# A change to a kernel

A Trainium2 kernel in raw Bass. Each change is traced through the code before it is run; then its result is given, and at the end why.

## The inputs

The reference program's inputs, by name, type and shape:

~~~text
x: float32 [32, 64, 256]
ctx_2048: float32 [32, 64, 256]
mask_BxS2_bk0: bool [32, 64]
g_xattn: float32 [2]
g_ffn: float32 [2]
L0_xattn_Wh: float32 [2, 128, 128]
L0_xattn_wg_w: float32 [256, 256]
L0_xattn_wo_w: float32 [256, 256]
L0_xattn_gn_gamma: float32 [256]
L0_xattn_gn_beta: float32 [256]
L0_ffn_gate_w: float32 [32, 256]
L0_ffn_bias_corr: float32 [32]
L0_ffn_up_w: float32 [32, 128, 256]
L0_ffn_down_w: float32 [32, 256, 128]
L0_ffn_shared_up_w: float32 [512, 256]
L0_ffn_shared_down_w: float32 [256, 512]
L1_ffn_w_gate: float32 [1024, 256]
L1_ffn_w_up: float32 [1024, 256]
L1_ffn_w_down: float32 [256, 1024]
L1_ffn_ln_weight: float32 [1024]
~~~

## The kernel

This version passes the check below. Parts that the changes do not touch are left out, as marked.

~~~python
from contextlib import ExitStack
import concourse.bass as bass
import numpy as np
from concourse import mybir
F32 = mybir.dt.float32
F16 = mybir.dt.float16
BF16 = mybir.dt.bfloat16
U32 = mybir.dt.uint32
I32 = mybir.dt.int32
U8 = mybir.dt.uint8
ALU = mybir.AluOpType
ACT = mybir.ActivationFunctionType
AX = mybir.AxisListType
P = 128
B, S, D = 32, 64, 256
T = B * S
NT = T // P
NP = NT // 2
K = D // P
H, HD = 2, 128
E, G, TOPG, TOPK, CAP = 32, 8, 4, 4, 128
HS = 512
NHS = HS // P
I = 1024
NI = I // P
NG = E // 2
ROUTE_SCALE = 2.5
GN_EPS, LN_EPS, RMS_EPS, Q_EPS = 1e-3, 1e-5, 1e-6, 1e-5
ROUND = 1.5 * 2.0 ** 23
NEG = -1.6e31
SM_SCALE = 1.0 / 16.0
RA, RA_MASK = 29, 22
RB = 17
class Item:
    def __init__(self, c, j=None):
        self.c, self.j, self.slot = c, j, c % 2
    def at(self, per=1, plus=0):
        if self.j is None:
            return self.c * per + plus
        assert self.c * per + plus >= 0
        return self.j * (2 * per) + (self.c * per + plus)
    def below(self, n):
        return self.j is None and self.c < n
def run_steps(eng, n, stages):
    top = max(lag for lag, _ in stages)
    first = top + 2
    turns = max(0, (n - first) // 2)
    def step(t):
        for lag, stage in stages:
            if 0 <= t - lag < n:
                stage(Item(t - lag), (t - lag) % 2)
    for t in range(first):
        step(t)
    if turns:
        with eng.Fori(0, turns) as j:
            for k in range(2):
                for lag, stage in stages:
                    stage(Item(first + k - lag, j), (first + k - lag) % 2)
    for t in range(first + 2 * turns, n + top):
        step(t)
def slot_free(done, i, per=1):
    return [] if i.below(2) else [(done, i.at(per, -per))]
def free(done, i, per=1, plus=0):
    return [] if i.below(1) else [(done, i.at(per, plus))]
def landed(i, s):
    return i.at(8, 16 - 8 * s)
def landed_before(done, i, s):
    return [] if i.below(2) else [(done, i.at(8, -8 * s))]
def build(nc, a, out):
    with ExitStack() as ctx:
        def sb(name, shape, dt=F32):
            return ctx.enter_context(nc.sbuf_tensor(name, shape, dt))
        def sem(name):
            return ctx.enter_context(nc.semaphore(name))
        psum = ctx.enter_context(nc.psum_tensor("psum", [P, 8, 512], F32))
        xn_dram = nc.dram_tensor("xn_dram", (T, D), F32, kind="Internal").ap()
        ye_dram = nc.dram_tensor("ye_dram", (E * CAP, D), F32, kind="Internal").ap()
# ... lines 78 to 103 left out
        q_w = sb("q_w", [P, 3, K * I], BF16)
# ... lines 105 to 132 left out
        rh = sb("rh", [P, 2, NHS * 2 * P])
        cring = rh[:, :, 0:K * 2 * P].rearrange("p s (k t) -> p s k t", k=K)
# ... lines 135 to 139 left out
        sc = sb("sc", [P, 2, E])
# ... lines 141 to 187 left out
        xqT = rh[:, 0, 4 * P:8 * P].bitcast(BF16).rearrange("p (s k t) -> p s k t", s=2, k=K)
# ... lines 189 to 205 left out
        c_cr = [sem(f"ctxT_ring_in{i}") for i in range(2)]
# ... lines 207 to 220 left out
        v1, vc1 = sem("values"), sem("values_copied")
        s1 = sem("scores1")
        am, at, bd = sem("a_matrix"), sem("a_transposed"), sem("a_blocks")
# ... lines 224 to 230 left out
        ra, pos2, rb, ix2, ia2 = sem("route_a"), sem("positions"), sem("route_b"), sem("slots_ready"), sem("slots_added")
# ... lines 232 to 235 left out
        yst = [sem(f"ye_stored{i}") for i in range(2)]
        gin = [[sem(f"rows_gathered{i}_{r}") for r in range(2)] for i in range(2)]
        c4, rs4, xn4 = sem("combined"), sem("x2_rstd"), sem("x2_normed")
        t4, xT4, sc4, mx4, ex4 = sem("x2_transposed"), sem("x2T_copied"), sem("scores4"), sem("scores_max"), sem("exp_done")
        pt4, pc4, ro4, x34 = sem("p_transposed"), sem("pT_copied"), sem("read_out"), sem("x3_stats")
        rs5, qa5, q5, t5, qT5 = sem("x3_rstd"), sem("x3_absmax"), sem("x3_quant"), sem("xq_transposed"), sem("xqT_copied")
        gu, sl, hd, ssd = sem("gate_up"), sem("silu_done"), sem("h_done"), sem("h_sumsq")
        hwd, hqd = sem("hw_done"), sem("h_quant")
        ht, hc, dwn, fo = sem("hq_transposed"), sem("hqT_copied"), sem("down_ready"), sem("x4_ready")
        wq_a, wq_s, wq_r, wq_g = sem("w_abs"), sem("w_total"), sem("w_scale"), sem("w_quant")
        mask_in, mk = sem("mask_in"), sem("mask_ready")
        ost = [sem(f"out_stored{i}") for i in range(2)]
        wait_values = {e.engine: [e.alloc_register(f"wait_value{n}") for n in range(4)]
                       for e in (nc.scalar, nc.vector, nc.gpsimd)}
        def hold(eng, *waits):
            waits = [(s, v) for s, v in waits if not isinstance(v, int) or v > 0]
            if eng.engine in wait_values and any(not isinstance(v, int) for _, v in waits):
                regs = iter(wait_values[eng.engine])
                values = []
                for _, v in waits:
                    if not isinstance(v, int):
                        reg = next(regs)
                        eng.reg_mov(reg, v)
                        v = reg
                    values.append(v)
                eng.wait_ge(half_ok, 1)
                waits = [(s, v) for (s, _), v in zip(waits, values)]
            for s, v in waits:
                eng.wait_ge(s, v)
        def tiles(i, n=2):
            return bass.ds(i.at(2), n)
        def tok(i):
            return bass.ds(i.at(2 * P), 2 * P)
        def xt(i, t):
            return x_all[:, bass.ds(i.at(2, t), 1), :].rearrange("p a d -> p (a d)")
        def bank(b, *shape):
            v = psum[:, b, :]
            if len(shape) == 2:
                return v.rearrange("p (a b) -> p a b", a=shape[0])
            return v
        block = ctx.enter_context(nc.Block())
        @block.sync
        def _(sp):
            for name, t in (("whT", whT), ("wh", wh)):
                sp.dma_start(t[:, :, :], a[name]).then_inc(c_in, 16)
            sp.dma_start(ident[:, :], a["c_ident"]).then_inc(c_in, 16)
            sp.dma_start(dn[:, :, :], a["c_dn"]).then_inc(c_in, 16)
            xv = a["x"].rearrange("(n p) d -> p n d", p=P)
            cv = a["ctx"].rearrange("(n p) d -> p n d", p=P)
            ctv = a["ctxT"].rearrange("(k p) t -> p k t", p=P)
            for i in range(2):
                sp.dma_start(x_all[:, tiles(Item(i)), :], xv[:, tiles(Item(i)), :]).then_inc(c_x[i], 16)
                sp.dma_start(cring[:, i, :, :], ctv[:, :, tok(Item(i))]).then_inc(c_cr[i], 16)
            with sp.Fori(0, (NP - 2) // 2) as j:
                for k in range(2):
                    i = Item(2 + k, j)
                    hold(sp, (c_x[k], i.at(8, -8 * k)))
                    sp.dma_start(x_all[:, tiles(i), :], xv[:, tiles(i), :]).then_inc(c_x[k], 16)
                    hold(sp, (s1, i.at(1, -1)))
                    sp.dma_start(cring[:, k, :, :], ctv[:, :, tok(i)]).then_inc(c_cr[k], 16)
            for name, t in (("wg", wg), ("wo", wo), ("gateT", gateT), ("shup", shup), ("shdn", shdn), ("gnp", gnp)):
                sp.dma_start(t[:, :, :], a[name]).then_inc(c_w2, 16)
            for name, t in (("c_tri", tri), ("c_iota_c", iota_c), ("c_iota_e", iota_e), ("c_tokid", tokid)):
                sp.dma_start(t[:, :], a[name]).then_inc(c_w2, 16)
            sp.dma_start(biasc[:, :], a["bias"].to_broadcast([P, E])).then_inc(c_w2, 16)
            sp.dma_start(upT[:, :, :, :], a["upT"]).then_inc(c_w3, 16)
            sp.dma_start(dnT[:, :, :], a["dnT"]).then_inc(c_w3, 16)
            sp.dma_start(ctx_all[:, :, :], cv).then_inc(c_ctx, 16)
            sp.dma_start(ctxT_all[:, :, :], ctv).then_inc(c_ctx, 16)
            xnv = xn_dram.rearrange("(n p) d -> p n d", p=P)
            def store_xn(i, s):
                hold(sp, (xn2, i.at(2, 2)))
                sp.dma_start(xnv[:, tiles(i), :], xn[:, s, :, :]).then_inc(xnst[s], 16)
            run_steps(sp, NP - 1, [(0, store_xn)])
            sp.wait_ge(o2, NP)
            sp.wait_ge(w2, NP)
            for n, name in enumerate(("w_gate", "w_up", "w_down")):
                sp.dma_start(wraw[:, n, :], a[name]).then_inc(c_w4, 16)
            store_xn(Item(NP - 1), (NP - 1) % 2)
            yev = ye_dram.rearrange("(e c) d -> c e d", c=CAP)
            def store_ye(i, s):
                hold(sp, (yc3, i.at(1, 1)))
                sp.dma_start(yev[:, tiles(i), :], yr[:, s, :, :]).then_inc(yst[s], 16)
            run_steps(sp, NG, [(0, store_ye)])
            sp.wait_ge(yc3, NG)
            sp.dma_start(lnw, a["lnw"].to_broadcast([P, I])).then_inc(c_lnw, 16)
            ov = out.rearrange("(n p) d -> p n d", p=P)
            def store_out(i, s):
                hold(sp, (fo, i.at(2, 2)))
                sp.dma_start(ov[:, tiles(i), :], x_all[:, tiles(i), :]).then_inc(ost[s], 16)
            run_steps(sp, NP, [(0, store_out)])
            for s in range(2):
                sp.wait_ge(ost[s], 16 * NP // 2)
        @block.gpsimd
        def _(pl):
# ... lines 331 to 347 left out
            def rstd(stats, val, mvb, veb, rsb, eps, done):
                def stage(i, s):
                    hold(pl, (stats, val(i)))
                    pl.tensor_scalar(veb[:, s, :], mvb[:, s, :, 1], eps, None, ALU.add).then_inc(done, 1)
                    hold(pl, (done, i.at(2, 1)))
                    pl.tensor_tensor(rsb[:, s, :], veb[:, s, :], mhalf[:, 0:2], ALU.pow).then_inc(done, 1)
                return stage
            run_steps(pl, NP, [(0, rstd(st1, lambda i: i.at(4, 4), mv, ve, rs, LN_EPS, rs1))])
            def square_shared(i, s):
                hold(pl, (rl2, i.at(1, 1)))
                pl.tensor_tensor(rh[:, s, :], rh[:, s, :], rh[:, s, :], ALU.mult).then_inc(sq2, 1)
# ... lines 359 to 386 left out
                def stage(i, s):
                    if part == 0:
                        hold(pl, *slot_free(c4, i, 12))
                        pl.tensor_copy(rix[:, s, :], dst_all[:, tiles(i), :].rearrange("p t k -> p (t k)"))\
                          .then_inc(rixs, 1)
                        hold(pl, (rixs, i.at(1, 1)))
                    for r in range(2 * part, 2 * part + 2):
                        pl.indirect_dma_start(
                            out=gath[:, s, r, :], out_offset=None, in_=ye_dram[:, :],
                            in_offset=bass.IndirectOffsetOnAxis(ap=rix[:, s, r:r + 1], axis=0),
                            bounds_check=E * CAP - 1, oob_is_err=False).then_inc(gin[s][r // TOPK], 16)
                return stage
            def read_weight(i, s):
                hold(pl, (ex4, i.at(1, 1)))
                pl.tensor_scalar(prt[:, s, :], smx[:, s, :], NEG / 2, tg[:, 1:2], ALU.is_gt, ALU.mult).then_inc(rws, 1)
                pl.tensor_tensor(prec[:, s, :], psumr[:, s, :], mone[:, :], ALU.pow).then_inc(rws, 1)
                hold(pl, (rws, i.at(3, 2)))
                pl.tensor_tensor(prt[:, s, :], prt[:, s, :], prec[:, s, :], ALU.mult).then_inc(rws, 1)
            def x_scale(i, s):
                hold(pl, (qa5, i.at(3, 3)), *slot_free(hd, i, 2))
                pl.tensor_scalar(qc[:, s, :], amx[:, s, :], Q_EPS, 1.0 / 127.0, ALU.max, ALU.mult).then_inc(xsc, 1)
                hold(pl, (xsc, i.at(4, 1)))
                pl.tensor_tensor(qs[:, s, :], qc[:, s, :], mone[:, :], ALU.pow).then_inc(xsc, 1)
                pl.tensor_scalar(cgs[:, s, :], qc[:, s, :], wmean[:, 0:1], None, ALU.mult).then_inc(xsc, 1)
                pl.tensor_scalar(cus[:, s, :], qc[:, s, :], wmean[:, 1:2], None, ALU.mult).then_inc(xsc, 1)
            def h_scale(t):
                def stage(i, s):
                    def step(n):
                        hold(pl, (hss[t], i.at(6, n)))
                    hold(pl, (ssd, i.at(2, t + 1)), (hwd, i.at(4, 2 * t + 2)), *free(fo, i, 2, t - 1))
                    pl.tensor_scalar(msq[:, t, :], sst[:, t, :], 1.0 / I, RMS_EPS, ALU.mult, ALU.add)\
                      .then_inc(hss[t], 1)
                    step(1)
                    pl.tensor_tensor(rq[:, t, :], msq[:, t, :], mhalf[:, 0:1], ALU.pow).then_inc(hss[t], 1)
                    step(2)
                    pl.tensor_scalar(hs1[:, t, 0:1], ham[:, t, :], rq[:, t, :], Q_EPS, ALU.mult, ALU.max)\
                      .then_inc(hss[t], 1)
                    step(3)
                    pl.tensor_tensor(hs1[:, t, 1:2], hs1[:, t, 0:1], mone[:, 0:1], ALU.pow).then_inc(hss[t], 1)
                    step(4)
                    pl.tensor_scalar(hs1[:, t, 2:3], hs1[:, t, 1:2], rq[:, t, :], 127.0, ALU.mult, ALU.mult).then_inc(hss[t], 1)
                    pl.tensor_tensor(hs1[:, t, 3:4], hs1[:, t, 0:1], wdown[:, :], ALU.mult).then_inc(hss[t], 1)
# ... lines 429 to 433 left out
                (0, rows(2)), (0, rows(3)), (2, h_scale(0)), (1, read_weight), (2, h_scale(1)),
                (1, rstd(x34, lambda i: i.at(6, 6), mvx, vex, rsx, LN_EPS, rs5)), (1, x_scale)])
        @block.scalar
        def _(act):
            def copy_to(dst_ap, src, done, func=ACT.Copy, **kw):
                return act.activation(dst_ap, src, func, **kw).then_inc(done, 1)
            act.wait_ge(gates_in, 16)
            act.activation(tg[:, :], gates[:, :], ACT.Tanh).then_inc(tg_ok, 1)
            act.wait_ge(gram_ps, 1)
            act.activation(gram[:, :, :], bank(0)[:, 0:H * HD].rearrange("p (h e) -> p h e", h=H), ACT.Copy)\
               .then_inc(gram_sb, 1)
            def p1_v(i, s):
                hold(act, (v1, i.at(1, 1)))
                copy_to(v_all[:, tiles(i), :], bank(1, 2, D), vc1)
            def p1_t(i, s):
                hold(act, (t1, i.at(1, 1)))
                copy_to(xhT_all[:, :, tok(i)], bank(2, K, 2 * P), xhT1)
            run_steps(act, NP, [(0, p1_t), (1, p1_v)])
            def affine(i, s):
                hold(act, (zt2, i.at(1, 1)), *slot_free(wy2, i))
                for k in range(K):
                    ins = act.activation(tr[:, s, k, :], bank(2, K, 2 * P)[:, k, :], ACT.Identity,
                                         scale=gnp[:, 0, k:k + 1], bias=gnp[:, 1, k:k + 1])
                ins.then_inc(aff, 1)
            def copy_xnT(i, s):
                hold(act, (t2, i.at(1, 1)), *slot_free(su2, i))
                copy_to(xnT[:, s, :, :], bank(2, K, 2 * P), xnT2)
            def tanh_logits(i, s):
                hold(act, (lg2, i.at(1, 1)), *free(ra, i, RA))
                copy_to(lgt[:, :], bank(5)[:, 0:2 * E], lt2, ACT.Tanh, scale=0.5)
            def relu_shared(i, s):
                hold(act, (su2, i.at(1, 1)), *slot_free(sd2, i))
                copy_to(rh[:, s, :].rearrange("p (b n) -> p b n", b=2), psum[:, 6:8, :], rl2, ACT.Relu)
            act.wait_ge(c_w2, 16 * 11)
            run_steps(act, NP, [(0, affine), (1, copy_xnT), (1, tanh_logits), (1, relu_shared)])
            def copy_xeT(i, s):
                hold(act, (t3, i.at(1, 1)), *slot_free(u3, i))
                copy_to(xeT[:, s, :, :], bank(2, K, 2 * P), xeT3)
            def square_h(i, s):
                hold(act, (ht3, i.at(1, 1)), *slot_free(yd3, i))
                copy_to(h2T[:, s, 0, :], bank(4)[:, 0:2 * P], h23, ACT.Square)
            act.wait_ge(c_w4, 48)
            for n in range(3):
                act.activation(q_w[:, n, :], wraw[:, n, :], ACT.Abs, accum_out=wabs[:, n:n + 1]).then_inc(wq_a, 1)
            run_steps(act, NG, [(0, copy_xeT), (1, square_h)])
            def copy_x2T(i, s):
                hold(act, (t4, i.at(1, 1)), *slot_free(sc4, i))
                copy_to(xnT[:, s, :, :], bank(4, K, 2 * P), xT4)
            def exps(i, s):
                hold(act, (mx4, i.at(2, 2)), *slot_free(pt4, i))
                for t in range(2):
                    ins = act.activation(pexp[:, s, t, :], bank(5)[:, t * P:(t + 1) * P], ACT.Exp, scale=SM_SCALE,
                                         bias=nmx[:, s, t:t + 1], accum_out=psumr[:, s, t:t + 1])
                ins.then_inc(ex4, 1)
            def copy_pT(i, s):
                hold(act, (pt4, i.at(1, 1)), *slot_free(ro4, i))
                copy_to(pT[:, s, :], bank(4)[:, 0:2 * P], pc4)
            def copy_xqT(i, s):
                hold(act, (t5, i.at(1, 1)), *slot_free(gu, i, 2))
                copy_to(xqT[:, s, :, :], bank(4, K, 2 * P), qT5, ACT.Identity, bias=mround[:, :])
            def silu(t):
                def stage(i, s):
                    hold(act, (gu, i.at(2, t + 1)), *free(hd, i, 2, t - 1))
                    act.activation(sg[:, t, :].rearrange("p (b n) -> p b n", b=2), psum[:, 0:2, :], ACT.Silu,
                                   scale=cgs[:, s, t:t + 1]).then_inc(sl, 1)
                return stage
            def sumsq(t):
                def stage(i, s):
                    hold(act, (hd, i.at(2, t + 1)), *([] if i.below(1) and t == 0 else [(ssd, i.at(2, t))]),
                         *free(hss[t], i, 6, -5))
                    act.activation(sqj, hh[:, t, :], ACT.Square, accum_out=sst[:, t, :]).then_inc(ssd, 1)
                return stage
            def copy_hqT(t, b):
                def stage(i, s):
                    hold(act, (ht, i.at(4, 2 * t + b + 1)), *free(dwn, i, 2, t - 1))
                    copy_to(hqT[:, t, b * 512:(b + 1) * 512], bank(7), hc, ACT.Identity, bias=mround[:, :])
                return stage
            def load_table(func, n):
                def stage(i, s):
                    if not (i.below(1) and n == 0):
                        hold(act, (tbl, i.at(2, n)))
                    act.activation(table[:, :], mround[:, :], func).then_inc(tbl, 1)
                return stage
            run_steps(act, NP, [
                (1, copy_xqT), (1, silu(0)), (1, sumsq(0)), (0, copy_x2T), (1, silu(1)), (1, load_table(ACT.Exp, 0)),
                (0, exps), (2, copy_hqT(1, 0)), (2, copy_hqT(1, 1)), (1, sumsq(1)), (0, copy_pT),
                (1, copy_hqT(0, 0)), (1, copy_hqT(0, 1)), (1, load_table(ACT.Silu, 1))])
        @block.tensor
        def _(pe):
            def mm_(o, l, r, first=True, last=True):
                return pe.matmul(o, l, r, start=first, stop=last, skip_group_check=True)
            pe.wait_ge(half_ok, 4)
# ... lines 526 to 529 left out
            for h in range(H):
                mm_(bank(3)[0:S, h * S:(h + 1) * S], bda[:, h, 0:S], bda[:, h, 0:S], h == 0, False)
            def p1_v(i, s):
                n16 = landed(i, s)
                hold(pe, (c_cr[s], n16), *free(vc1, i))
                for t in range(2):
                    for h in range(H):
                        ins = mm_(bank(1, 2, D)[:, t, h * HD:(h + 1) * HD],
                                  cring[:, s, h, t * P:(t + 1) * P], wh[:, h, :])
                ins.then_inc(v1, 1)
            def p1_t(i, s):
                hold(pe, (xh1, i.at(2, 2)), *free(xhT1, i))
                for t in range(2):
                    for k in range(K):
                        ins = pe.transpose(bank(2, K, 2 * P)[:, k, t * P:(t + 1) * P],
                                           xn[:, s, t, k * P:(k + 1) * P], ident[:, :])
                ins.then_inc(t1, 1)
            def p1_p(i, s):
                hold(pe, (xhT1, i.at(1, 1)), *free(ptc1, i))
                for h in range(H):
                    ins = mm_(bank(0, H, 2 * P)[:, h, :], gram[:, h, :], xhT_all[:, h, tok(i)])
                ins.then_inc(pt1, 1)
            def p1_s(i, s):
                hold(pe, (ptc1, i.at(1, 1)))
                for b in range(4):
                    for h in range(H):
                        ins = mm_(bank(3)[0:S, h * S:(h + 1) * S], ptr[:, s, h, b * S:(b + 1) * S],
                                  cring[:, s, h, b * S:(b + 1) * S], False, False)
                ins.then_inc(s1, 1)
# ... lines 559 to 564 left out
            def p2_o(i, s):
                hold(pe, *free(z2, i, 2))
                for h in range(H):
                    ins = mm_(bank(0, 2, D)[:, :, h * HD:(h + 1) * HD], bda[:, h, :],
                              v_all[:, tiles(i), h * HD:(h + 1) * HD])
                ins.then_inc(o2, 1)
            def p2_w(i, s):
                hold(pe, *free(wy2, i))
                for j in range(K):
                    for k in range(K):
                        ins = mm_(bank(3, K, 2 * P)[:, j, :], wg[:, k, j * P:(j + 1) * P], xhT_all[:, k, tok(i)],
                                  k == 0, k == K - 1)
                ins.then_inc(w2, 1)
            def p2_zt(i, s):
                hold(pe, (z2, i.at(2, 2)), *slot_free(xnT2, i))
                for t in range(2):
                    for k in range(K):
                        ins = pe.transpose(bank(2, K, 2 * P)[:, k, t * P:(t + 1) * P],
                                           zr[:, s, t, k * P:(k + 1) * P], ident[:, :])
                ins.then_inc(zt2, 1)
# ... lines 585 to 630 left out
            def p2_ix(i, s):
                hold(pe, (rb, i.at(RB, RB)), *free(ia2, i))
                for r in range(8):
                    ins = mm_(bank(1)[:, 2 * E:3 * E], ck[:, r, :], te[:, r // TOPK, (r % TOPK) * E:(r % TOPK + 1) * E],
                              r == 0, r == 7)
                ins.then_inc(ix2, 1)
# ... lines 637 to 657 left out
            def p3_ht(i, s):
                hold(pe, (hr3, i.at(1, 1)), *free(h23, i))
                for e in range(2):
                    ins = pe.transpose(bank(4)[:, e * P:(e + 1) * P], hr[:, s, 0, e * P:(e + 1) * P], ident[:, :])
                ins.then_inc(ht3, 1)
# ... lines 663 to 673 left out
            def x2t(i, s):
# ... lines 675 to 679 left out
                ins.then_inc(t4, 1)
            def score(i, s):
                hold(pe, (xT4, i.at(1, 1)), *free(ex4, i))
                for t in range(2):
# ... lines 684 to 689 left out
                ins.then_inc(sc4, 1)
            def pt(i, s):
                hold(pe, (ex4, i.at(1, 1)), (xT4, i.at(1, 1)))
                for t in range(2):
                    ins = pe.transpose(bank(4)[:, t * P:(t + 1) * P], pexp[:, s, t, :], ident[:, :])
                ins.then_inc(pt4, 1)
            def read(i, s):
                hold(pe, (pc4, i.at(1, 1)), *free(x34, i, 6, -4))
                for t in range(2):
                    ins = mm_(bank(6, 2, D)[:, t, :], pT[:, s, t * P:(t + 1) * P],
                              ctx_all[:, bass.ds(i.at(2, t), 1), :].rearrange("p a d -> p (a d)"))
                ins.then_inc(ro4, 1)
            def xqt(i, s):
                hold(pe, (q5, i.at(2, 2)), (pc4, i.at(1, 1)))
                for t in range(2):
                    for k in range(K):
                        ins = pe.transpose(bank(4, K, 2 * P)[:, k, t * P:(t + 1) * P],
                                           xq[:, s, t, k * P:(k + 1) * P], ident[:, :])
                ins.then_inc(t5, 1)
            def gateup(t):
                def stage(i, s):
                    hold(pe, (qT5, i.at(1, 1)), *([] if i.below(1) and t == 0 else [(sl, i.at(2, t)), (hd, i.at(2, t))]),
                         *(free(fo, i, 2, -1) if t == 0 else []))
                    for w in range(2):
                        for b in range(2):
                            for k in range(K):
                                ins = mm_(psum[:, 2 * w + b, :], xqT[:, s, k, t * P:(t + 1) * P],
                                          q_w[:, w, k * I + b * 512:k * I + (b + 1) * 512], k == 0, k == K - 1)
                    ins.then_inc(gu, 1)
                return stage
            def hqt(t, b):
                def stage(i, s):
                    first = i.below(1) and t == 0 and b == 0
                    hold(pe, (hqd, i.at(2, t + 1)), *([] if first else [(hc, i.at(4, 2 * t + b))]))
                    for c in range(4):
                        ins = pe.transpose(bank(7)[:, c * P:(c + 1) * P],
                                           hq[:, t, (4 * b + c) * P:(4 * b + c + 1) * P], ident[:, :])
                    ins.then_inc(ht, 1)
                return stage
            def down(t):
                def stage(i, s):
                    last = i.j is None and i.c == NP - 1
                    hold(pe, (hc, i.at(4, 2 * t + 2)), (sl, i.at(2, 4 if t and not last else 2)),
                         *free(fo, i, 2, t - 1))
                    for c in range(NI):
                        ins = mm_(bank(t)[:, 0:D], hqT[:, t, c * P:(c + 1) * P],
                                  q_w[:, 2, c * D:(c + 1) * D], c == 0, c == NI - 1)
                    ins.then_inc(dwn, 1)
                return stage
            pe.wait_ge(c_ctx, 32)
            pe.wait_ge(mk, 2)
            pe.wait_ge(wqs, 3 * NG)
            run_steps(pe, NP, [
                (1, xqt), (1, gateup(0)), (1, gateup(1)), (0, x2t), (0, score), (2, hqt(1, 0)), (2, hqt(1, 1)),
                (2, down(1)), (0, pt), (0, read), (1, hqt(0, 0)), (1, hqt(0, 1)), (1, down(0))])
        @block.vector
        def _(dve):
            class Chain:
                def __init__(self, s_, i, per):
                    self.s, self.i, self.per, self.n = s_, i, per, 0
                def __call__(self, ins):
                    self.n += 1
                    return ins.then_inc(self.s, 1)
                def sync(self, but=0):
                    hold(dve, (self.s, self.i.at(self.per, self.n - but)))
                def end(self):
                    assert self.n == self.per, (self.n, self.per)
            def stats(c, src, s, bnb, mvb):
                for t in range(2):
                    c(dve.bn_stats(bnb[:, s, t, :], src(t)))
                for t in range(2):
                    c.sync(1 - t)
                    c(dve.bn_aggr(mvb[:, s, t, :], bnb[:, s, t, :]))
            dve.wait_ge(half_ok, 1)
            def p1_stats(i, s):
                n16 = landed(i, s)
                hold(dve, (c_x[s], n16))
                c = Chain(st1, i, 4)
                stats(c, lambda t: xt(i, t), s, bn, mv)
                c.end()
            def normalise(rsem, src, s, i, mvb, rsb, done, dest, *waits):
                hold(dve, (rsem, i.at(2, 2)), *waits)
                for t in range(2):
                    dve.tensor_scalar(dest[:, s, t, :], src(t), mvb[:, s, t, 0:1], rsb[:, s, t:t + 1],
                                      ALU.subtract, ALU.mult).then_inc(done, 1)
            def xtile(i):
                return lambda t: xt(i, t)
            def p1_norm(i, s):
                normalise(rs1, xtile(i), s, i, mv, rs, xh1, xn, (st1, i.at(4, 4)), *slot_free(t1, i))
            def p1_pt(i, s):
                hold(dve, (pt1, i.at(1, 1)), *slot_free(s1, i))
                dve.tensor_copy(ptr[:, s, :, :], bank(0, H, 2 * P)).then_inc(ptc1, 1)
            run_steps(dve, NP, [(0, p1_stats), (1, p1_pt), (0, p1_norm)])
            dve.wait_ge(s1, NP)
            dve.tensor_tensor(amat[:, :, 0:S], bank(3)[0:S, 0:H * S].rearrange("p (h t) -> p h t", h=H),
                              dn[:, :, :], ALU.mult).then_inc(am, 1)
# ... lines 786 to 794 left out
            for h in range(H):
                for b in range(2):
                    dve.tensor_copy(bda[b * S:(b + 1) * S, h, b * S:(b + 1) * S],
                                    bank(4)[b * S:(b + 1) * S, h * S:(h + 1) * S]).then_inc(bd, 1)
            def o_stats(i, s):
                hold(dve, (o2, i.at(1, 1)))
                c = Chain(sto, i, 4)
                stats(c, lambda t: bank(0, 2, D)[:, t, :], s, bn, mv)
                c.end()
            def z(i, s):
                normalise(rso, lambda t: bank(0, 2, D)[:, t, :], s, i, mv, rs, z2, zr, (sto, i.at(4, 4)), *slot_free(zt2, i))
            def wy(i, s):
                hold(dve, (aff, i.at(1, 1)), (w2, i.at(1, 1)), *slot_free(y2, i))
                dve.scalar_tensor_tensor(wyT[:, s, :, :], bank(3, K, 2 * P), 0.0, tr[:, s, :, :],
                                         ALU.max, ALU.mult).then_inc(wy2, 1)
            def x1(i, s):
                hold(dve, (y2, i.at(1, 1)))
                c = Chain(x2, i, 5)
# ... lines 813 to 816 left out
                c.end()
            def xn_(i, s):
                st = landed_before(xnst[s], i, s)
                normalise(rs2, xtile(i), s, i, mvx, rsx, xn2, xn, (x2, i.at(5, 5)), *slot_free(t2, i), *st)
            def shared(i, s):
                hold(dve, (sd2, i.at(1, 1)))
                dve.scalar_tensor_tensor(x_all[:, tiles(i), :], bank(4, 2, D), tg[:, 2:3], x_all[:, tiles(i), :],
                                         ALU.mult, ALU.add).then_inc(sa2, 1)
            def route_a(i, s):
                hold(dve, (lt2, i.at(1, 1)))
                c = Chain(ra, i, RA)
                c(dve.tensor_scalar(sig[:, :, :], lgt[:, :].rearrange("p (t e) -> p t e", t=2), 0.5, 0.5,
                                    ALU.mult, ALU.add))
                c.sync()
                c(dve.tensor_tensor(sc[:, :, :], sig[:, :, :], biasc[:, None, :].to_broadcast([P, 2, E]), ALU.add))
                c.sync()
                v = sc[:, :, :].rearrange("p t (g m) -> p (t g) m", g=G)
                c(dve.tensor_tensor(psm[:, :, 0:2], v[:, :, 0:4:2], v[:, :, 1:4:2], ALU.add))
                c(dve.tensor_tensor(psm[:, :, 2:4], v[:, :, 0:2], v[:, :, 2:4], ALU.add))
                c(dve.tensor_tensor(psm[:, :, 4:5], v[:, :, 0:1], v[:, :, 3:4], ALU.add))
                c(dve.tensor_tensor(psm[:, :, 5:6], v[:, :, 1:2], v[:, :, 2:3], ALU.add))
                c.sync()
                c(dve.tensor_reduce(gs[:, :], psm[:, :, :], AX.X, ALU.max))
                c.sync()
                for t in range(2):
                    c(dve.max(m8[:, t, :], gs[:, t * G:(t + 1) * G]))
                c.sync()
                for t in range(2):
                    c(dve.max_index(i8[:, t, :], m8[:, t, :], gs[:, t * G:(t + 1) * G]))
                c.sync()
                c(dve.tensor_copy(gif[:, :, :], i8[:, :, 0:TOPG]))
                c.sync()
                c(dve.tensor_tensor(eqg[:, :, :, :], iota_e[:, None, 0:G, None].to_broadcast([P, 2, G, TOPG]),
                                    gif[:, :, None, :].to_broadcast([P, 2, G, TOPG]), ALU.is_equal))
                c.sync()
                c(dve.tensor_reduce(gm[:, :], eqg[:, :, :, :].rearrange("p t g k -> p (t g) k"), AX.X, ALU.add))
                c.sync()
                c(dve.tensor_tensor(msc[:, :, :].rearrange("p t (g m) -> p (t g) m", g=G), v,
# ... lines 855 to 857 left out
                    c(dve.max(m8[:, t, :], msc[:, t, :]))
                c.sync()
                for t in range(2):
                    c(dve.max_index(i8[:, t, :], m8[:, t, :], msc[:, t, :]))
                c.sync()
                c(dve.tensor_copy(eif[:, :, :], i8[:, :, 0:TOPK]))
                c.sync()
                c(dve.tensor_tensor(oh[:, :, :, :], iota_e[:, None, None, :].to_broadcast([P, 2, TOPK, E]),
                                    eif[:, :, :, None].to_broadcast([P, 2, TOPK, E]), ALU.is_equal))
                c.sync()
                with nc.allow_low_precision(reason="sums of at most one 1"):
                    c(dve.tensor_reduce(mm[:, :, :], oh[:, :, :, :].rearrange("p t k e -> p t e k"), AX.X, ALU.add))
                assert c.n == RA_MASK, c.n
# ... lines 871 to 879 left out
                c(dve.reciprocal(wrec[:, :, :], wden[:, :, :]))
                c.sync()
                c(dve.tensor_tensor(wn[:, :, :], w4[:, :, :], wrec[:, :, :].to_broadcast([P, 2, TOPK]), ALU.mult))
                c.sync()
                c(dve.tensor_scalar(wn[:, :, :], wn[:, :, :], tg[:, 2:3], ROUTE_SCALE, ALU.mult, ALU.mult))
                c.end()
            def route_b(i, s):
                hold(dve, (pos2, i.at(1, 1)), (ra, i.at(RA, RA)), *free(ix2, i))
                c = Chain(rb, i, RB)
                pos = bank(1)[:, 0:2 * E].rearrange("p (t e) -> p t e", t=2)
                c(dve.tensor_tensor(wsel[:, :, :, :], oh[:, :, :, :],
                                    pos[:, :, None, :].to_broadcast([P, 2, TOPK, E]), ALU.mult))
                c(dve.tensor_tensor(mcum[:, :], mcum[:, :], mm[:, 0, :], ALU.add))
                c.sync()
                c(dve.tensor_tensor(mcum[:, :], mcum[:, :], mm[:, 1, :], ALU.add))
                c(dve.tensor_reduce(posk[:, :, :], wsel[:, :, :, :], AX.X, ALU.add))
                c.sync()
                c(dve.tensor_scalar(vald[:, :, :], posk[:, :, :], float(CAP), None, ALU.is_lt))
                c(dve.tensor_scalar(dst[:, :, :], posk[:, :, :], float(CAP - 1), None, ALU.min))
                c.sync()
                c(dve.tensor_tensor(wk_all[:, tiles(i), :], wn[:, :, :], vald[:, :, :], ALU.mult))
                c(dve.scalar_tensor_tensor(dst_all[:, tiles(i), :], eif[:, :, :], float(CAP), dst[:, :, :],
                                           ALU.mult, ALU.add))
                c(dve.tensor_tensor(te[:, :, :], oh[:, :, :, :].rearrange("p t k e -> p t (k e)"),
                                    tokid[:, tiles(i), None].to_broadcast([P, 2, TOPK * E]), ALU.mult))
                for r in range(8):
                    c(dve.tensor_scalar(ck[:, r, :], iota_c[:, :], posk[:, r // TOPK, r % TOPK:r % TOPK + 1], None,
                                        ALU.is_equal))
                c.end()
            def add_slots(i, s):
                hold(dve, (ix2, i.at(1, 1)), *free(ia2, i))
                dve.tensor_tensor(idxf[:, :], bank(1)[:, 2 * E:3 * E], idxf[:, :], ALU.add).then_inc(ia2, 1)
            dve.wait_ge(c_w2, 16 * 11)
            dve.wait_ge(tg_ok, 1)
            run_steps(dve, NP, [(0, o_stats), (2, route_a), (3, add_slots), (0, z), (1, x1), (0, wy), (1, xn_),
                                (2, route_b), (2, shared)])
            dve.wait_ge(ia2, NP)
            dve.tensor_copy(idxi[:, :], idxf[:, :]).then_inc(idx_ok, 1)
            def relu_h(i, s):
                hold(dve, (u3, i.at(1, 1)), *slot_free(ht3, i))
                dve.tensor_scalar(hr[:, s, 0, :], bank(3)[:, 0:2 * P], 0.0, None, ALU.max).then_inc(hr3, 1)
            def copy_y(i, s):
                st = landed_before(yst[s], i, s)
                hold(dve, (yd3, i.at(1, 1)), *st)
                dve.tensor_copy(yr[:, s, :, :], bank(s, 2, D)).then_inc(yc3, 1)
# ... lines 925 to 938 left out
                c.sync()
                c(dve.tensor_scalar(q_w[:, :, cols], v, ROUND - 1.0, ROUND, ALU.max, ALU.subtract))
                c.end()
            run_steps(dve, NG, [(1, relu_h), (0, ternary), (2, copy_y)])
            def combine(i, s):
                c = Chain(c4, i, 12)
                hold(dve, *[(gin[s][t], i.at(8 * TOPK, 16 * TOPK - 8 * TOPK * s)) for t in range(2)])
                for k in range(TOPK):
                    for t in range(2):
                        if k > 0:
                            c.sync(1)
                        w = wk_all[:, bass.ds(i.at(2, t), 1), k:k + 1].rearrange("p a b -> p (a b)")
                        c(dve.scalar_tensor_tensor(xt(i, t), gath[:, s, t * TOPK + k, :], w, xt(i, t),
                                                   ALU.mult, ALU.add))
                c.sync()
                stats(c, xtile(i), s, bn, mv)
                c.end()
            def x2n(i, s):
                normalise(rs4, xtile(i), s, i, mv, rs, xn4, xn, (c4, i.at(12, 12)), *slot_free(t4, i))
            def smax(i, s):
                hold(dve, (sc4, i.at(1, 1)), *slot_free(x34, i, 6))
                dve.tensor_reduce(smx[:, s, :], bank(5)[:, 0:2 * P].rearrange("p (t m) -> p t m", t=2), AX.X, ALU.max)\
                   .then_inc(mx4, 1)
                hold(dve, (mx4, i.at(2, 1)))
                dve.tensor_scalar(nmx[:, s, :], smx[:, s, :], -SM_SCALE, None, ALU.mult).then_inc(mx4, 1)
# ... lines 964 to 981 left out
            def x3_quant(i, s):
                hold(dve, (xsc, i.at(4, 4)), *slot_free(t5, i))
                for t in range(2):
                    dve.tensor_scalar(xq[:, s, t, :], x3n[:, s, t, :], qs[:, s, t:t + 1], ROUND, ALU.mult, ALU.add)\
                       .then_inc(q5, 1)
            def h_(t):
                def stage(i, s):
                    hold(dve, (sl, i.at(2, t + 1)), *free(ssd, i, 2, t - 1))
                    dve.scalar_tensor_tensor(hh[:, t, :].rearrange("p (b n) -> p b n", b=2), psum[:, 2:4, :],
                                             cus[:, s, t:t + 1], sg[:, t, :].rearrange("p (b n) -> p b n", b=2),
                                             ALU.mult, ALU.mult).then_inc(hd, 1)
                return stage
            def hw_(t):
                def stage(i, s):
                    hold(dve, (hd, i.at(2, t + 1)))
                    dve.tensor_tensor(hw[:, t, :], hh[:, t, :], lnw[:, :], ALU.mult).then_inc(hwd, 1)
                    hold(dve, (hwd, i.at(4, 2 * t + 1)))
                    dve.tensor_reduce(ham[:, t, :], hw[:, t, :], AX.X, ALU.max, apply_absolute_value=True)\
                       .then_inc(hwd, 1)
                return stage
            def hquant(t):
                def stage(i, s):
                    hold(dve, (hss[t], i.at(6, 6)), *free(ht, i, 4, 2 * t - 2))
                    dve.tensor_scalar(hq[:, t, :], hw[:, t, :], hs1[:, t, 2:3], ROUND, ALU.mult, ALU.add)\
                       .then_inc(hqd, 1)
                return stage
            def final(t):
                def stage(i, s):
                    hold(dve, (dwn, i.at(2, t + 1)))
                    dve.scalar_tensor_tensor(xt(i, t), bank(t)[:, 0:D], hs1[:, t, 3:4], xt(i, t),
                                             ALU.mult, ALU.add).then_inc(fo, 1)
                return stage
            dve.wait_ge(c_lnw, 16)
# ... lines 1015 to 1017 left out
def decay_masks():
    gam = (1.0 - 2.0 ** (-5.0 - np.arange(H, dtype=np.float32))).astype(np.float32)
    idx = np.arange(S, dtype=np.float32)
    expo = idx[None, :] - idx[:, None]
    d = np.where(expo[None] <= 0, gam[:, None, None] ** np.minimum(expo, 0)[None], np.float32(0)).astype(np.float32)
    d = d / np.sqrt(d.sum(axis=-1))[:, None, :]
    return np.ascontiguousarray((d / np.sqrt(np.float32(HD))).astype(np.float32).transpose(1, 0, 2))
def kernel(**inputs):
# ... lines 1026 to 1029 left out
    def cont(w):
        return np.ascontiguousarray(w)
    def blocks(w, rows=P):
        return cont(w.reshape(-1, rows, w.shape[-1]).transpose(1, 0, 2))
    feeds = {
# ... lines 1035 to 1058 left out
        "c_iota_c": np.tile(np.arange(P, dtype=np.float16), (P, 1)),
        "c_iota_e": np.tile(np.arange(E, dtype=np.float32), (P, 1)),
# ... lines 1061 to 1064 left out
    for name, w in feeds.items():
        arrays[f"in_{name}_dram"] = w
        aps[name] = nc.dram_tensor(f"in_{name}_dram", w.shape, mybir.dt.from_np(w.dtype), kind="ExternalInput").ap()
    out = nc.dram_tensor("out_0_dram", (T, D), F32, kind="ExternalOutput").ap()
# ... lines 1069 to 1072 left out
~~~

## The check

Each version is built for the chip and then run in the instruction-level simulator with its race detector on. The run must end, and the outputs must be finite and agree with the reference within bounds. A version can fail by a data race, a semaphore race, a deadlock, NaN or inf, wrong values, a read of memory that it has not written, or a refusal by the build. The simulator fills memory that was never written with NaN and refuses most reads of bytes that still belong to an earlier tile. The race detector takes semaphore waits and drains, with what follows from them, as order. Queue order serves between TensorE's matmuls and transposes, except in the row-tile case below; on another engine it does not order a compute instruction's write after an earlier compute instruction's read, whatever the distance. It also counts as data races, when nothing orders them, two engines on one PSUM bank and 32-partition quadrant, reads included; two matmuls from different row tiles of one tiling mode into one bank and quadrant; and two Pool instructions in which different Q7 cores both read or both write the same 16 partitions, the cores being counted from each operand's start partition. A wait on an engine's compute instruction covers its earlier compute instructions. Most reads of SBUF or PSUM bytes last written under another tensor's name are refused, padding included.

## Change 1, to the kernel above

~~~diff
--- before.py
+++ after.py
@@ -239,7 +239,7 @@
         t4, xT4, sc4, mx4, ex4 = sem("x2_transposed"), sem("x2T_copied"), sem("scores4"), sem("scores_max"), sem("exp_done")
         pt4, pc4, ro4, x34 = sem("p_transposed"), sem("pT_copied"), sem("read_out"), sem("x3_stats")
         rs5, qa5, q5, t5, qT5 = sem("x3_rstd"), sem("x3_absmax"), sem("x3_quant"), sem("xq_transposed"), sem("xqT_copied")
-        gu, sl, hd, ssd = sem("gate_up"), sem("silu_done"), sem("h_done"), sem("h_sumsq")
+        ga, gu, sl, hd, ssd = sem("gate_ready"), sem("up_ready"), sem("silu_done"), sem("h_done"), sem("h_sumsq")
         hwd, hqd = sem("hw_done"), sem("h_quant")
         ht, hc, dwn, fo = sem("hq_transposed"), sem("hqT_copied"), sem("down_ready"), sem("x4_ready")
         wq_a, wq_s, wq_r, wq_g = sem("w_abs"), sem("w_total"), sem("w_scale"), sem("w_quant")
@@ -285,19 +285,18 @@
             ctv = a["ctxT"].rearrange("(k p) t -> p k t", p=P)
             for i in range(2):
                 sp.dma_start(x_all[:, tiles(Item(i)), :], xv[:, tiles(Item(i)), :]).then_inc(c_x[i], 16)
-                sp.dma_start(cring[:, i, :, :], ctv[:, :, tok(Item(i))]).then_inc(c_cr[i], 16)
             with sp.Fori(0, (NP - 2) // 2) as j:
                 for k in range(2):
                     i = Item(2 + k, j)
                     hold(sp, (c_x[k], i.at(8, -8 * k)))
                     sp.dma_start(x_all[:, tiles(i), :], xv[:, tiles(i), :]).then_inc(c_x[k], 16)
-                    hold(sp, (s1, i.at(1, -1)))
-                    sp.dma_start(cring[:, k, :, :], ctv[:, :, tok(i)]).then_inc(c_cr[k], 16)
+            sp.wait_ge(v1, NP // 2)
             for name, t in (("wg", wg), ("wo", wo), ("gateT", gateT), ("shup", shup), ("shdn", shdn), ("gnp", gnp)):
                 sp.dma_start(t[:, :, :], a[name]).then_inc(c_w2, 16)
             for name, t in (("c_tri", tri), ("c_iota_c", iota_c), ("c_iota_e", iota_e), ("c_tokid", tokid)):
                 sp.dma_start(t[:, :], a[name]).then_inc(c_w2, 16)
             sp.dma_start(biasc[:, :], a["bias"].to_broadcast([P, E])).then_inc(c_w2, 16)
+            sp.wait_ge(v1, NP)
             sp.dma_start(upT[:, :, :, :], a["upT"]).then_inc(c_w3, 16)
             sp.dma_start(dnT[:, :, :], a["dnT"]).then_inc(c_w3, 16)
             sp.dma_start(ctx_all[:, :, :], cv).then_inc(c_ctx, 16)
@@ -437,6 +436,11 @@
         def _(act):
             def copy_to(dst_ap, src, done, func=ACT.Copy, **kw):
                 return act.activation(dst_ap, src, func, **kw).then_inc(done, 1)
+            ring = a["ctxT"].rearrange("(k p) t -> p k t", p=P)
+            def load_ring(i, s):
+                hold(act, *slot_free(s1, i))
+                act.dma_start(cring[:, s, :, :], ring[:, :, tok(i)]).then_inc(c_cr[s], 16)
+            load_ring(Item(0), 0)
             act.wait_ge(gates_in, 16)
             act.activation(tg[:, :], gates[:, :], ACT.Tanh).then_inc(tg_ok, 1)
             act.wait_ge(gram_ps, 1)
@@ -448,7 +452,10 @@
             def p1_t(i, s):
                 hold(act, (t1, i.at(1, 1)))
                 copy_to(xhT_all[:, :, tok(i)], bank(2, K, 2 * P), xhT1)
-            run_steps(act, NP, [(0, p1_t), (1, p1_v)])
+            def load_ring_next(i, s):
+                load_ring(i, s)
+            load_ring(Item(1), 1)
+            run_steps(act, NP, [(1, p1_t), (2, p1_v), (0, load_ring_next)])
             def affine(i, s):
                 hold(act, (zt2, i.at(1, 1)), *slot_free(wy2, i))
                 for k in range(K):
@@ -493,7 +500,7 @@
                 copy_to(xqT[:, s, :, :], bank(4, K, 2 * P), qT5, ACT.Identity, bias=mround[:, :])
             def silu(t):
                 def stage(i, s):
-                    hold(act, (gu, i.at(2, t + 1)), *free(hd, i, 2, t - 1))
+                    hold(act, (ga, i.at(2, t + 1)), *free(hd, i, 2, t - 1))
                     act.activation(sg[:, t, :].rearrange("p (b n) -> p b n", b=2), psum[:, 0:2, :], ACT.Silu,
                                    scale=cgs[:, s, t:t + 1]).then_inc(sl, 1)
                 return stage
@@ -516,7 +523,7 @@
                 return stage
             run_steps(act, NP, [
                 (1, copy_xqT), (1, silu(0)), (1, sumsq(0)), (0, copy_x2T), (1, silu(1)), (1, load_table(ACT.Exp, 0)),
-                (0, exps), (2, copy_hqT(1, 0)), (2, copy_hqT(1, 1)), (1, sumsq(1)), (0, copy_pT),
+                (0, exps), (2, copy_hqT(1, 0)), (2, copy_hqT(1, 1)), (0, copy_pT), (1, sumsq(1)),
                 (1, copy_hqT(0, 0)), (1, copy_hqT(0, 1)), (1, load_table(ACT.Silu, 1))])
         @block.tensor
         def _(pe):
@@ -706,16 +713,18 @@
                         ins = pe.transpose(bank(4, K, 2 * P)[:, k, t * P:(t + 1) * P],
                                            xq[:, s, t, k * P:(k + 1) * P], ident[:, :])
                 ins.then_inc(t5, 1)
-            def gateup(t):
-                def stage(i, s):
-                    hold(pe, (qT5, i.at(1, 1)), *([] if i.below(1) and t == 0 else [(sl, i.at(2, t)), (hd, i.at(2, t))]),
-                         *(free(fo, i, 2, -1) if t == 0 else []))
-                    for w in range(2):
-                        for b in range(2):
-                            for k in range(K):
-                                ins = mm_(psum[:, 2 * w + b, :], xqT[:, s, k, t * P:(t + 1) * P],
-                                          q_w[:, w, k * I + b * 512:k * I + (b + 1) * 512], k == 0, k == K - 1)
-                    ins.then_inc(gu, 1)
+            def project(w, t):
+                def stage(i, s):
+                    if w == 0:
+                        hold(pe, (qT5, i.at(1, 1)), *([] if i.below(1) and t == 0 else [(sl, i.at(2, t))]),
+                             *(free(fo, i, 2, -1) if t == 0 else []))
+                    else:
+                        hold(pe, (qT5, i.at(1, 1)), *([] if i.below(1) and t == 0 else [(hd, i.at(2, t))]))
+                    for b in range(2):
+                        for k in range(K):
+                            ins = mm_(psum[:, 2 * w + b, :], xqT[:, s, k, t * P:(t + 1) * P],
+                                      q_w[:, w, k * I + b * 512:k * I + (b + 1) * 512], k == 0, k == K - 1)
+                    ins.then_inc(gu if w else ga, 1)
                 return stage
             def hqt(t, b):
                 def stage(i, s):
@@ -740,8 +749,8 @@
             pe.wait_ge(mk, 2)
             pe.wait_ge(wqs, 3 * NG)
             run_steps(pe, NP, [
-                (1, xqt), (1, gateup(0)), (1, gateup(1)), (0, x2t), (0, score), (2, hqt(1, 0)), (2, hqt(1, 1)),
-                (2, down(1)), (0, pt), (0, read), (1, hqt(0, 0)), (1, hqt(0, 1)), (1, down(0))])
+                (1, xqt), (1, project(0, 0)), (1, project(1, 0)), (1, project(0, 1)), (1, project(1, 1)), (0, x2t), (0, score), (2, hqt(1, 0)), (2, hqt(1, 1)),
+                (0, pt), (2, down(1)), (0, read), (1, hqt(0, 0)), (1, hqt(0, 1)), (1, down(0))])
         @block.vector
         def _(dve):
             class Chain:
@@ -942,11 +951,14 @@
             run_steps(dve, NG, [(1, relu_h), (0, ternary), (2, copy_y)])
             def combine(i, s):
                 c = Chain(c4, i, 12)
-                hold(dve, *[(gin[s][t], i.at(8 * TOPK, 16 * TOPK - 8 * TOPK * s)) for t in range(2)])
-                for k in range(TOPK):
-                    for t in range(2):
+                if not i.below(1):
+                    hold(dve, *[(gin[s][t], i.at(8 * TOPK, 16 * TOPK - 8 * TOPK * s)) for t in range(2)])
+                order = [(k, t) for k in range(TOPK) for t in range(2)]
+                for k, t in sorted(order, key=lambda kt: kt[1]) if i.below(1) else order:
+                        if i.below(1) and k == 0:
+                            dve.wait_ge(gin[s][t], 16 * TOPK)
                         if k > 0:
-                            c.sync(1)
+                            c.sync(0 if i.below(1) else 1)
                         w = wk_all[:, bass.ds(i.at(2, t), 1), k:k + 1].rearrange("p a b -> p (a b)")
                         c(dve.scalar_tensor_tensor(xt(i, t), gath[:, s, t * TOPK + k, :], w, xt(i, t),
                                                    ALU.mult, ALU.add))
@@ -986,7 +998,7 @@
                        .then_inc(q5, 1)
             def h_(t):
                 def stage(i, s):
-                    hold(dve, (sl, i.at(2, t + 1)), *free(ssd, i, 2, t - 1))
+                    hold(dve, (gu, i.at(2, t + 1)), (sl, i.at(2, t + 1)), *free(ssd, i, 2, t - 1))
                     dve.scalar_tensor_tensor(hh[:, t, :].rearrange("p (b n) -> p b n", b=2), psum[:, 2:4, :],
                                              cus[:, s, t:t + 1], sg[:, t, :].rearrange("p (b n) -> p b n", b=2),
                                              ALU.mult, ALU.mult).then_inc(hd, 1)
~~~

### Trace

1. The diff, in order.
- Semaphores: `ga` is added, and `gu` is renamed "up_ready".
- SP: both `cring` DMAs and the `s1` hold go. `sp.wait_ge(v1, NP // 2)` and `sp.wait_ge(v1, NP)` come in around the weight loads.
- ACT: `load_ring` issues the `cring` DMAs on `c_cr[s]`. It is called for Item(0) at the top, for Item(1) before phase 1, and through `load_ring_next` at lag 0. `p1_t` and `p1_v` move to lags 1 and 2.
- ACT `silu` waits on `ga`. `copy_pT` now precedes `sumsq(1)`.
- PE: `gateup` splits into `project(w, t)`, banks 0-1 for w=0 and 2-3 for w=1. `pt` now precedes `down(1)`.
- DVE: `combine` treats item 0 in t-major order with separate waits. `h_` also waits on `gu`.

2. Sizes: T = 2048, NT = 16, NP = 8. The phase 1 `run_steps` on ACT has top = 2, first = 4 and turns = (8-4)//2 = 2. Steps t = 0..3 are straight, 4..7 are in the loop, 8 and 9 are the tail.

3. SP waits. `v1` gets one increment per `p1_v`, 8 in all. SP's wait for 4 follows all eight x loads. Those loads wait only on `c_x`, so PE and DVE progress does not need the later SP work. `wg`, `upT` and the rest are used after phase 1 by the printed waits on `c_w2`. No cycle appears here. Whether any of those destinations aliases another tensor lies in left-out allocation lines.

4. ACT blocking. At step t, ACT does `p1_t`(t-1), `p1_v`(t-2), then the load of item t, which holds `s1 >= t-1`, that is `p1_s`(t-2). This needs `xhT1` for item t-2, already issued, and the DVE copy `ptc1`. For t = 4: `p1_t`(3), `p1_v`(2), then `s1 >= 3`. For t = 7: `s1 >= 6`. The printed dependencies of `p1_s`(t-2) do not include the load being held, so no deadlock follows from these lines.

5. Are the ring loads issued once per item? `load_ring(Item(0), 0)` runs at the top of ACT, and `load_ring(Item(1), 1)` just before `run_steps`. The lag-0 stage is `load_ring_next`, whose whole body is `load_ring(i, s)`. `run_steps` calls it for every `0 <= t - lag < n`, so t = 0 gives Item(0) and t = 1 gives Item(1). Nothing shifts the item by two or skips those below 2. The issue list is 0, 1, 0, 1, 2, 3, ..., 7: ten DMAs, five on each `c_cr` semaphore, where the PE counts four.

6. Is the repeat of item 0 ordered with the first? `slot_free(s1, i)` returns `[]` for `i.below(2)`, so it waits for nothing. Between the two issues ACT waits on `gates_in` and `gram_ps`. `gates_in` is a separate load. The printed PE lines before phase 1 show no wait on `c_cr`; the gram matmul itself is left out, though ACT never waits on `c_cr` in any printed line. The Trainium skill's DMA page says that two DMAs, even on one queue, are not ordered against each other and only the full completion semaphore gives that order. So two writes to `cring[:, 0, :, :]` are unordered.

7. Is the repeat ordered against readers? PE `p1_v`(0) holds `(c_cr[s], n16)`: `landed` at c=0, s=0 gives 16. It then reads `cring[:, 0, h, ...]`, and `p1_s`(0) reads the same slot. The first load satisfies 16, and the second load at t = 0 may be writing meanwhile, with no `v1` or `s1` hold in front. Equal bytes do not remove the conflict. For item 1, the repeat at t = 1 comes after ACT's `p1_t`(0), which waits only `t1 >= 1`; that orders nothing against `p1_v`(1), whose wait is `landed` = 8 + 16 - 8 = 16.

8. Consequence for counts. For item 2 the PE waits `c_cr[0] >= 32`. The repeated load of item 0 already takes the semaphore to 32, so the PE can read slot 0 while item 2's own load, issued after `s1 >= 1`, is still outstanding. Item 4 waits 48, reached by item 2's load, and so on: each wait is one load early. Also, increments of two DMAs in flight on `c_cr[0]` can jointly meet 16, a semaphore race and the hazard that the DMA page describes for a shared semaphore. Stale values would follow later.

9. `project`. At i, `project(0,0)` waits `sl >= 2i` and `fo >= 2i-1`. `down(1)` of item i-2 has its final at `fo = 2i-2`, and `down(0)` of item i-1 at 2i-1, so banks 0 and 1 are free. `project(1,0)` waits `hd >= 2i`, covering the DVE read of banks 2-3. `project(0,1)` waits `sl >= 2i+1`, `project(1,1)` `hd >= 2i+1`. `silu` reads banks 0-1 after `ga`; `h_` reads banks 2-3 after `gu`. `copy_xqT` frees `xqT` on `gu`, incremented by the last projection, and PE queue order covers the gate matmuls. These hold.

10. Reorders. `down(1)` of item t-2 waits `sl >= 2(t-2)+4`, silu(1) of item t-1, which ACT issues before `exps`. `pt` writes bank 4 after `ex4` and `xT4`, and `copy_pT` now needs only `pt4`. `sumsq(1)` waits `hd` and `hss`, not PE `read`. No ring of waits is found among them.

11. `combine`, item 0. The sorted order is (0..3, t=0), then (0..3, t=1). Each t at k=0 waits `gin[0][t] >= 64`, which equals four gathers of 16. For k > 0, `c.sync(0)` waits every earlier chain step, so the read-modify-write of `xt` is ordered. The chain still counts 8 + 4 = 12.

12. Weighing: the phase 4 edits close. The doubled loads of items 0 and 1 are certain on every schedule. Two faults come from them: unordered writes to one `cring` slot (with PE reads beside them), and `c_cr` increments that different loads can supply. The repeated DMA touches its bytes before its completion increment, so the memory conflict should be met first, with the semaphore race close behind and wrong values after. The forecast is failure by a data race on `cring`.

Verdict before the run: it fails with a data race (chance of passing: 3 in 100).

### Result

The version failed with a data race.

~~~text
RaceCondition: Single-core race (core 0)
WRITE(rh) without proper synchronization with prior op WRITE(rh) that updates ctxT_ring_in0 to 16, but this WRITE only waited on ctxT_ring_in0 >= 0. Both are SDMA packets (numbered per (queue, engine) ring, over the whole run, in the order their producers registered them): prior is packets on HWDGE queue of Activation (qActDynamicHW) engines 0,1,2,3,4,5,6,7,8,9,10,11,12,13,14,15 (#0 on engine 0); current is packets on HWDGE queue of Activation (qActDynamicHW) engines 0,1,2,3,4,5,6,7,8,9,10,11,12,13,14,15 (#2 on engine 0): same ring (engine 0), but no packet from #0 up to (not including) #2 car [cut]
Prior Instruction I-1123 : ACT DMACopy out=[dt.float32@rh_set:[[2048, 128], [256, 2], [1, 256]]] in=[dt.float32@in_ctxT_dram_set:[[2048, 128], [262144, 2], [1, 256]]] queue=qActDynamicHW mode=Copy oob_is_err=True cce_op=AluOpType.bypass single_packet=False ant_dge_precooked=True  update:S[ctxT_ring_in0]+=16
Current Instruction I-1129 : ACT DMACopy out=[dt.float32@rh_set:[[2048, 128], [256, 2], [1, 256]]] in=[dt.float32@in_ctxT_dram_set:[[2048, 128], [262144, 2], [1, 256]]] queue=qActDynamicHW mode=Copy oob_is_err=True cce_op=AluOpType.bypass single_packet=False ant_dge_precooked=True  update:S[ctxT_ring_in0]+=16
~~~

## Trying a fix

Steps 5 and 6 of the trace already found this fault. The prior write, I-1123, is `load_ring(Item(0), 0)`; the current one, I-1129, is its repeat through `load_ring_next`. Both fill slot 0 of `rh` and increment `ctxT_ring_in0`. The line is cut after "car". The stage must skip the two preloaded items.

~~~diff
--- before.py
+++ after.py
@@ -454,5 +454,6 @@
                 copy_to(xhT_all[:, :, tok(i)], bank(2, K, 2 * P), xhT1)
             def load_ring_next(i, s):
-                load_ring(i, s)
+                if not i.below(2):
+                    load_ring(i, s)
             load_ring(Item(1), 1)
             run_steps(act, NP, [(1, p1_t), (2, p1_v), (0, load_ring_next)])
~~~

Eight loads remain, four on each `c_cr` semaphore, so the PE's waits of 16, 32, 48 and 64 match. Each load from item 2 on holds `s1 >= c - 1`, after the slot's last reads. At step t the ACT has already issued the copies that `p1_s` of t-2 needs, so no cycle shows. The left-out PE order, and aliases of the weight tiles that SP now loads earlier, remain the risk. Chance of passing: 84 in 100.

The patched version passed the check.

The run confirms that the guard removes the fault and that the rest of change 1, kept in full, passes with it; the patched version was not run on a chip. The patch cures the fault: it drops two surplus loads and adds no wait. The risks that the forecast left open, PE's left-out order and aliases of the weight tiles, did not show in this check.

## Why change 1 failed

The rule is from the Trainium skill's DMA page: one queue does not order two DMAs' writes, and only the full completion count does. Before the change, SP preloaded `range(2)` and its loop began at `Item(2 + k, j)` behind an `s1` hold, so no slot was loaded again before its readers were done.

A chip is at risk too. The two reported writes carry equal bytes, but the extra 16 on each `c_cr` lets PE pass its wait for item 2 before item 2's own load has landed. Stale context would then be read (not run).

The trace in hindsight. The forecast was right, and steps 5 and 6 decided it. Two details are wrong, and neither bears on the fault. Step 3 puts `upT` under the printed waits on `c_w2`, but `upT` counts on `c_w3`, whose wait is not printed. Step 10 says that `copy_pT` needs only `pt4`, but from item 2 on it also holds `ro4` through `slot_free(ro4, i)`, that is, PE's `read` two items earlier.

The message confirms the unordered pair of writes. It does not name the PE read beside a repeat (step 7) or the early count (step 8); the patched version has neither, with four loads per semaphore. The patched version differs from the failing one only in the guard, so its run bears out, for this check, that the moved SP waits, ACT's blocking loads, the split `project`, the reorders and `combine` for item 0 bring no fault. That covers the aliasing that step 3 left open.

To carry over. When loads move into a software pipeline that also has hand-issued first loads, list the items each call site issues, and check that none is issued twice and that every slot's semaphore count matches its waits. A helper that skips its wait for the first two items gives a repeated load no order at all.
